# A change to a kernel

A Trainium2 kernel in raw Bass. Each change is traced through the code before it is run; then its result is given, and at the end why.

## The inputs

From the reference program:

~~~python
kernel_name = 'mk_adaln_d1_jaxref_r4_884b7f'
~~~

The reference program's inputs, by name, type and shape:

~~~text
L0_attn_x: float32 [2, 1024, 512]
L0_attn_Wq: float32 [512, 2048]
L0_attn_Wk: float32 [512, 512]
L0_attn_Wv: float32 [512, 512]
L0_attn_Wo: float32 [2048, 512]
L0_ffn_w_gate_up: float32 [4096, 512]
L0_ffn_w_proj: float32 [512, 2048]
L0_c: float32 [2, 512]
L0_wmod: float32 [512, 3072]
~~~

## The kernel

This version passes the check below. Parts that the changes do not touch are left out, as marked.

~~~python
from contextlib import ExitStack
import concourse.bass as bass
import numpy as np
from concourse import mybir
ALU = mybir.AluOpType
ACT = mybir.ActivationFunctionType
AX = mybir.AxisListType
F32 = mybir.dt.float32
F32R = mybir.dt.float32r
BF16 = mybir.dt.bfloat16
P = 128
B, S, E = 2, 1024, 512
T = B * S
H, KVH, D = 32, 8, 64
GQ = H // KVH
HID = 4 * E
QG = 64
CT = E // P
NCH = T // 512
# ... lines 20 to 24 left out
SHIFT, SCALE, GATE = (0, 3), (1, 4), (2, 5)
# ... lines 26 to 33 left out
class Chain:
    def __init__(self, eng, sem, base=0):
        self.eng, self.sem, self.base, self.n = eng, sem, base, 0
    def done(self, ins):
        self.n += 1
        return ins.then_inc(self.sem, 1)
    def wait(self):
        self.eng.wait_ge(self.sem, self.base + self.n)
    def step(self, ins):
        self.done(ins)
        self.wait()
def rsqrt_steps(link, dve, act_sqrt, var, tmp, out):
    act_sqrt()
    link(dve.reciprocal(out, tmp))
    link(dve.tensor_tensor(tmp, out, out, ALU.mult))
# ... lines 49 to 65 stand in the diff
        var = sb("var", [P, 4], F32)
        tmp = sb("tmp", [P, 4], F32)
        rstd = sb("rstd", [P, 4], F32)
# ... lines 69 to 141 stand in the diff
                chain.wait()
                dve.tensor_scalar(var[:], mv[:, :, 1], LN_EPS, None, ALU.add).then_inc(var_ready, 1)
            def normalise(n):
                def root():
                    dve.wait_ge(sqrt_done, n + 1)
                rsqrt_steps(chain.step, dve, root, var[:], tmp[:], rstd[:])
# ... lines 148 to 230 stand in the diff
NT = len(TILES)
PAIRS = 8
LAG = 2
P_RING = 3
S_BANK, T_BANK, O_BANK, X_BANK = 0, 4, 6, 7
ROWS = [(0, 0), (0, 1), (0, 2), (0, 3), (1, 0), (1, 1), (1, 2), (1, 3)]
ROW_AT = [0, 1, 3, 4, 5, 6, 6, 7]
ROW_BANK = [0, 2, 0, 2, 0, 1, 2, 3]
ROW_FREED = [3, 2, 2, 2, 2, 3, 3, 4]
RB = PAIRS * len(ROWS)
ROWS_BEFORE = 8
X_USES = [("kv", 1, 1, 1), ("v", 1, 0, 7), ("qx", 1, 0, 9), ("qx", 1, 1, 14), ("qy", 1, 0, 19), ("qy", 1, 1, 24),
          ("kv", 0, 0, 31), ("kv", 0, 1, 36), ("v", 0, 0, 42), ("qx", 0, 0, 44), ("qx", 0, 1, 49), ("qy", 0, 0, 54),
          ("qy", 0, 1, 59), ("kv", 1, 0, 68)]
X_HERE = 6
LAST_ROW = {("qx", 0): 39, ("qy", 0): 55, ("qx", 1): 7, ("qy", 1): 23}
X_BODY = len(X_USES)
DEN_COLS = 32
UNITS, UNIT_STEPS = 6, 12
UW = 512
# ... lines 251 to 256 stand in the diff
        self.upto = [sum(amounts[:n + 1]) for n in range(len(amounts))]
        self.early = self.per - sum(amounts[:here]) if here is not None else 0
    def await_(self, eng, g, n):
        n, more = n % len(self.upto), n // len(self.upto)
        value = g * self.per + (self.upto[n] + self.early + more * self.per)
        if not (isinstance(value, int) and value <= 0):
            eng.wait_ge(self.sem, value)
WN = GQ * D + 2 * D
def load_weights(sp, wq, wk, wv, w_raw, w_in, g):
    for w, at, n in ((wq, 0, GQ * D), (wk, GQ * D, D), (wv, GQ * D + D, D)):
# ... lines 267 to 278 stand in the diff
        rot_s = sb("rot_s", [P, 2, 512], F32)
        rot_x = sb("rot_x", [P, 2, 512], F32)
        q_hl = sb("q_hl", [P, GQ, S], F32R)
# ... lines 282 to 288 stand in the diff
        rd_all = sb("rd_all", [D, 2, 512], F32)
        negm = sb("negm", [P, len(ROWS)], F32)
# ... lines 291 to 296 left out
        w_hat = sb("w_hat", [P, UW], BF16)
        gsum = sb("gsum", [P, NG], F32)
# ... lines 299 to 306 stand in the diff
        o_shifted = [sem("o_shifted%d" % i) for i in range(2)]
        x_ready, x_used, vt_ready, khi_ready, k_ready, vhi_ready = [sem(n) for n in (
            "x_ready", "x_used", "vt_ready", "khi_ready", "k_ready", "vhi_ready")]
        swapped, rotated, qhi_ready, qlo_ready, q_placed = [[sem("%s%d" % (n, i)) for i in range(2)] for n in (
            "swapped", "rotated", "qhi_ready", "qlo_ready", "q_placed")]
        rd_ready, rd_flipped, rd_out = [sem(n) for n in ("rd_ready", "rd_flipped", "rd_out")]
        rd_in = [sem("rd_in%d" % i) for i in range(2)]
        wf_in, abs_ready, sign_ready, gsum_ready, gscale_ready, above_ready, picked, hat_ready, dif_ready, mag_ready, tern_ready, tern_out = [
            sem("t_" + n) for n in ("in", "abs", "sign", "gsum", "gscale", "above", "picked", "hat", "dif", "mag", "tern", "out")]
        block = ctx.enter_context(nc.Block())
# ... lines 317 to 322 left out
        uses_x, uses_done = [Events(s, [1] * X_BODY, X_HERE) for s in (x_ready, x_used)]
# ... lines 324 to 330 left out
        BUF = [[n for n, x in enumerate(X_USES) if x[0] != "v" and x[2] == buf] for buf in range(2)]
# ... lines 332 to 339 left out
        pairs_rd, pairs_flip = [Events(s, [1] * PAIRS, None) for s in (rd_ready, rd_flipped)]
        pairs_out = Events(rd_out, [64] * PAIRS, None)
        units_in, units_out = [Events(s, [16] * UNITS, None) for s in (wf_in, tern_out)]
        units_abs, units_sign, units_sum, units_scale, units_above, units_picked, units_hat, units_dif, units_mag, units_tern = [
# ... lines 344 to 350 stand in the diff
                self.g, self.low, self.high = g, low, high
            def holds(self, back, first, last):
                return first <= self.low - back and self.high - back <= last
            def rows(self, T, delay):
                out = []
                for r in range(RB):
                    at = r // 8 * 9 + ROW_AT[r % 8] + delay
# ... lines 358 to 382 left out
            def blocks(self, T, delay):
                out = []
                for n in range(2 * PAIRS):
                    end = 9 * (n // 2) + (8 if n % 2 else BIG[n // 2 % 4])
                    for back in range(2):
                        if end + delay - STEPS * back == T and self.holds(back, 0, KVH - 1):
# ... lines 389 to 395 stand in the diff
            for g in range(KVH):
                for T in range(STEPS):
                    step(Body(g, g, g), T)
# ... lines 399 to 432 left out
        def _(sp):
# ... lines 434 to 455 left out
            def save_den(g, n):
                pairs_flip.await_(sp, g, n)
                for b in range(P // DEN_COLS):
                    rows = slice(DEN_COLS * b, DEN_COLS * b + DEN_COLS)
                    sp.dma_start(rden_dram[n % 2, :, rows], rd_turned[rows.start:rows.start + len(ROWS), n % 2, :]).then_inc(rd_out, 16)
            def spread_den(g, n):
                if n % 2 == 0:
                    pairs_out.await_(sp, g, n // 2)
                row = rden_dram[n // 2 % 2, GQ * (n % 2):GQ * (n % 2) + GQ, :].rearrange("(o h) q -> o (h q)", o=1)
                blocks_s.await_(sp, g, n - 2)
                sp.dma_start(rd_all[:, n % 2, :], row.broadcast_to([D, GQ * P])).then_inc(rd_in[n % 2], 16)
            def step(body, T):
# ... lines 468 to 473 left out
                for k in range(2):
                    for g, n in body.pairs(T, 5 + 2 * k):
# ... lines 476 to 492 stand in the diff
                    kv_vt.await_(pe, g, KV.index((n - 1) % X_BODY) - (len(KV) if n == 0 else 0))
            def project(g, n, k):
                kind, unit, part, _ = X_USES[n]
                if k == 0:
                    if n == X_HERE:
                        splits_lo.await_(pe, g, 0)
                    await_x(g, n)
                at = GQ * D if kind == "kv" else part * P
# ... lines 501 to 513 left out
            def turn_values(g, n):
                for t in range(ST):
                    i = pe.transpose(ps[:, X_BANK, t * D:(t + 1) * D], rot_c[D:P, t // 4, t % 4 * P:t % 4 * P + P],
                                     ident[D:P, D:P])
                i.then_inc(x_ready, 1)
# ... lines 519 to 524 stand in the diff
                            kv_lo.await_(pe, g, KV.index(n))
                            kv_hi.await_(pe, g, KV.index(n))
# ... lines 527 to 535 left out
                for k0 in range(0, nk, 512):
                    n = min(512, nk - k0)
                    bank = S_BANK + ROW_BANK[k] + k0 // 512
                    pe.matmul(ps[:, bank, 0:n], q, k_hh[:, unit, k0:k0 + n], start=True, stop=False)
                    ins = pe.matmul(ps[:, bank, 0:n], q, k_l0[:, unit, k0:k0 + n], start=False, stop=(k0 + n < nk))
# ... lines 541 to 546 stand in the diff
                for h in range(GQ):
                    ins = pe.transpose(ps[:, T_BANK + T % 2, h * P:(h + 1) * P],
                                       p_32[:, parity, h, column * P:(column + 1) * P], ident[:])
# ... lines 550 to 555 stand in the diff
                if j == 0:
                    blocks_o.await_(pe, g, block_ - 1)
                tiles_lo.await_(pe, g, T)
# ... lines 559 to 565 stand in the diff
                    turn(g, t)
                for g, t in body.tile(T, LAG):
                    values(g, t)
                for g, n, k in body.uses(T, 1, CT - 1, kinds=("kv", "qx", "qy")):
                    project(g, n, k + 1)
                for g, n, _ in body.uses(T, 0, kinds=("v",)):
                    turn_values(g, n)
                for g, r in body.rows(T, 0):
                    scores(g, r)
                for g, n, k in body.uses(T, 0, kinds=("kv", "qx", "qy")):
                    project(g, n, 0)
            bodies(pe, step)
        @block.scalar
        def _(act):
# ... lines 580 to 586 left out
            def shift(g, n):
                blocks_o.await_(act, g, n)
                act.dma_start(o_low[:, n % 2, :], o_sb[D:P, n % 2, :]).then_inc(o_shifted[n % 2], 16)
# ... lines 590 to 593 left out
            def high(g, T):
                tiles_t.await_(act, g, T)
                tiles_pv.await_(act, g, T - P_RING)
# ... lines 597 to 602 stand in the diff
            def exponentials(g, r):
# ... lines 604 to 606 left out
                s = ps[:, S_BANK:S_BANK + 4, :].rearrange("p b c -> p (b c)")[:, ROW_BANK[k] * 512:ROW_BANK[k] * 512 + nk]
# ... lines 608 to 620 stand in the diff
                    await_buffer(act, g, n)
                    act.copy(rot_c[D:P, buf, :], ps[D:P, X_BANK, :]).then_inc(vt_ready, 1)
                for g, n, _ in body.uses(T, 1, kinds=("v",)):
                    unit = X_USES[n][1]
                    uses_x.await_(act, g, n)
                    tiles_pv.await_(act, g, (36 if unit == 0 else 0) - 1)
                    act.copy(v_hl[:, unit, :, 0:D],
                             ps[:, X_BANK, :].rearrange("p (t d) -> p t d", d=D)).then_inc(vhi_ready, 1)
# ... lines 629 to 636 left out
                for g, n, _ in body.uses(T, 8, kinds=("kv",)):
                    _, unit, part, _ = X_USES[n]
# ... lines 639 to 656 left out
            bodies(act, step)
# ... lines 658 to 664 stand in the diff
                                  ALU.subtract).then_inc(plo_ready, 1)
            def maximum(g, r):
                _, _, i, _, _, k = row_of(r)
# ... lines 668 to 671 left out
            def rotary_products(g, n):
                kind, unit, part, _ = X_USES[n]
                buf = buf_of(n)
                uses_x.await_(dve, g, n)
                rows = D if kind == "kv" else P
# ... lines 677 to 680 left out
                else:
                    out = [r[:, buf, :].rearrange("p (q c) -> p q c", q=2) for r in (rot_c, rot_s)]
                    src = ps[:, X_BANK, :].rearrange("p (q c) -> p q c", q=2)
# ... lines 684 to 690 stand in the diff
                for g, n, _ in body.uses(T, 1, kinds=("v",)):
                    unit = X_USES[n][1]
                    v_high.await_(dve, g, V.index(n))
                    dve.tensor_tensor(v_hl[:, unit, :, D:P], ps[:, X_BANK, :].rearrange("p (t d) -> p t d", d=D),
                                      v_hl[:, unit, :, 0:D].bitcast(F32), ALU.subtract).then_inc(x_used, 1)
                for g, r in body.rows(T, 1):
                    maximum(g, r)
                for g, t in body.tile(T, 0):
# ... lines 699 to 704 stand in the diff
                    pairs_out.await_(dve, g, n - 2)
                    dve.transpose(rd_turned[:, n % 2, :], rd[:, n % 2, :]).then_inc(rd_flipped, 1)
                for g, u in body.units(T, 4):
                    units_abs.await_(dve, g, u)
                    dve.tensor_reduce(gsum[:], w_abs[:].rearrange("p (g e) -> p g e", e=QG), AX.X,
                                      ALU.add).then_inc(gsum_ready, 1)
                for g, u in body.units(T, 5):
                    units_sum.await_(dve, g, u)
                    dve.tensor_scalar(gscale[:], gsum[:], 1.0 / QG, 1e-8, ALU.mult, ALU.max).then_inc(gscale_ready, 1)
# ... lines 714 to 773 left out
HT = HALF // P
# ... lines 775 to 784 left out
        sb = lambda n, s, d: ctx.enter_context(nc.sbuf_tensor(n, s, d))
        sem = lambda n: ctx.enter_context(nc.semaphore(n))
# ... lines 787 to 789 left out
        xt = sb("xt_c", [P, 2, HT, E], F32)
# ... lines 791 to 794 left out
        ps = ctx.enter_context(nc.psum_tensor("ps_c", [P, 2, HT, 512], F32))
# ... lines 796 to 798 left out
        tern_in, ga_in, x_in = [[sem("c_%s%d" % (n, i)) for i in range(2)] for n in ("tern_in", "ga_in", "x_in")]
        o_in = [sem("c_o_in%d" % i) for i in range(O_RING)]
        turned, tern_out, id_ready = [sem("c_" + n) for n in ("turned", "tern_out", "id")]
        block = ctx.enter_context(nc.Block())
# ... lines 803 to 861 left out
            def turn(n, first, unit):
                pe.wait_ge(tern_in[unit % 2], n * (16 * TERNS // 2) + 16 * (unit // 2 + 1))
                if not (first and unit < 2):
                    pe.wait_ge(tern_out, n * TERNS + (unit - 1))
                for j in range(8):
                    i = pe.transpose(ps_t[:, unit % 2, j * P:(j + 1) * P], w_tern[:, unit % 2, j * P:(j + 1) * P], ident_b[:])
                i.then_inc(turned, 1)
# ... lines 869 to 925 left out
        def _(pool):
            pool.memset(free[:], 0.0).then_inc(x2_out[1], 16)
# ... lines 928 to 960 left out
class Rows:
    LN_LINKS = 8 + 5
    def __init__(self, nc, ctx):
        sb = lambda n, s: ctx.enter_context(nc.sbuf_tensor(n, s, F32))
        sem = lambda n: ctx.enter_context(nc.semaphore("d_" + n))
        self.x2, self.xn, self.sums = sb("x2_d", [P, 2, 4, E]), sb("xn_d", [P, 4, E]), sb("x2_c", [P, 2, HT, E])
        self.bst, self.mv = sb("bst_d", [P, 4, 6]), sb("mv_d", [P, 4, 2])
        self.var, self.tmp, self.rstd = [sb(n + "_d", [P, 2, 4]) for n in ("var", "tmp", "rstd")]
        self.x2_in = [sem("x2_in0"), sem("x2_in1")]
        self.link, self.var_ready, self.sqrt_done, self.xn_ready = [sem(n) for n in ("link_ln", "var", "sqrt", "xn")]
# ... lines 971 to 975 left out
    def statistics(self, dve, n, parity, between=None):
        chain = Chain(dve, self.link, n * self.LN_LINKS)
        dve.wait_ge(self.x2_in[parity], self.loads(n, parity))
        for t in range(4):
            chain.done(dve.bn_stats(self.bst[:, t, :], self.x2[:, parity, t, :]))
        chain.wait()
        if between is not None:
            between()
        for t in range(4):
            chain.done(dve.bn_aggr(self.mv[:, t, :], self.bst[:, t, :]))
        chain.wait()
        dve.tensor_scalar(self.var[:, 0], self.mv[:, :, 1], LN_EPS, None, ALU.add).then_inc(self.var_ready, 1)
    def root(self, act, n):
        act.wait_ge(self.var_ready, n + 1)
        act.activation(self.tmp[:, 0], self.var[:, 0], ACT.Sqrt).then_inc(self.sqrt_done, 1)
    def normalise(self, dve, n, parity):
        chain = Chain(dve, self.link, n * self.LN_LINKS + 8)
        rsqrt_steps(chain.step, dve, lambda: dve.wait_ge(self.sqrt_done, n + 1), self.var[:, 0], self.tmp[:, 0], self.rstd[:, 0])
        for t in range(4):
            i = dve.tensor_scalar(self.xn[:, t, :], self.x2[:, parity, t, :], self.mv[:, t, 0:1], self.rstd[:, 0, t:t + 1],
                                  ALU.subtract, ALU.mult)
        i.then_inc(self.xn_ready, 1)
def load_output_weights(sp, wo, wo_raw, wo_in, i):
    sp.dma_start(wo_raw[:, i % 2], wo[2 * i * P:2 * (i + 1) * P, :].rearrange("(k p) n -> p k n", p=P)).then_inc(wo_in[i % 2], 16)
def feed_forward(nc, x2_dram, gates_dram, out, ident, modT, gu_bf, wp_bf, gu_f, wp_f, rows, x2_out):
    with ExitStack() as ctx:
        sb = lambda n, s, d: ctx.enter_context(nc.sbuf_tensor(n, s, d))
        sem = lambda n: ctx.enter_context(nc.semaphore(n))
# ... lines 1004 to 1009 left out
        x2, xn, var, tmp, rstd, xn_ready = rows.x2, rows.xn, rows.var, rows.tmp, rows.rstd, rows.xn_ready
# ... lines 1011 to 1024 left out
        ps = ctx.enter_context(nc.psum_tensor("ps_d", [P, 8, 512], F32))
        Y_BANK, G_BANK = 0, 4
# ... lines 1027 to 1033 left out
        block = ctx.enter_context(nc.Block())
# ... lines 1035 to 1116 left out
        def modulate(act, n):
            act.wait_ge(tr_done, n + 1)
            act.wait_ge(mod_picked, n + 1)
            for k in range(CT):
                act.activation(xn[:, k, :], ps[:, G_BANK + k, :], ACT.Identity,
                               bias=modc[:, 0, k:k + 1], scale=modc[:, 1, k:k + 1]).then_inc(h32_ready, 1)
# ... lines 1123 to 1159 left out
        def _(pool):
            pool.memset(ones[:], 1.0).then_inc(one_ready, 1)
            pool.memset(free[:], 0.0).then_inc(out_done, 16)
            def body(n, parity, first, last):
                for m in range(MT):
                    pool.wait_ge(a_ready, n * MT + (m + 1))
                    if m == 0:
                        if not first:
                            pool.wait_ge(ssq_turned, n)
                        pool.tensor_tensor(ssq[:], a_32[:, 0, :], a_32[:, 0, :], ALU.mult).then_inc(ssq_ready, 1)
                    else:
                        pool.wait_ge(ssq_ready, n * MT + m)
                        pool.tensor_tensor(sq[:], a_32[:, m % 2, :], a_32[:, m % 2, :], ALU.mult).then_inc(sq_ready, 1)
                        pool.wait_ge(sq_ready, n * (MT - 1) + m)
                        pool.tensor_tensor(ssq[:], ssq[:], sq[:], ALU.add).then_inc(ssq_ready, 1)
            chunks(pool, body)
        @block.vector
        def _(dve):
            RMS_LINKS = 5
            def pick_mod(n):
                dve.tensor_copy(modc[:].unsqueeze(1), mod_n[:, bass.ds(n, 1)]).then_inc(mod_picked, 1)
            def statistics(n, parity):
                def between():
                    dve.wait_ge(h32_ready, CT * n)
                    pick_mod(n)
                rows.statistics(dve, n, parity, between)
            def split(n, parity, k):
                dve.wait_ge(h32_ready, n * CT + (k + 1))
                dve.tensor_copy(h_hi[:, parity, k, :], xn[:, k, :]).then_inc(h_split, 1)
                dve.wait_ge(h_split, n * CT + (k + 1))
                dve.tensor_tensor(h_lo[:, parity, k, :], xn[:, k, :], h_hi[:, parity, k, :].bitcast(F32), ALU.subtract).then_inc(h_ready, 1)
# ... lines 1191 to 1214 left out
                def low(m):
                    dve.wait_ge(ahi_ready, n * MT + (m + 1))
                    dve.tensor_tensor(a_lo[:, m % 2, :], a_32[:, m % 2, :], a_hi[:, m % 2, :].bitcast(F32),
                                      ALU.subtract).then_inc(alo_ready, 1)
# ... lines 1219 to 1250 left out
def transformer_block(nc, x, wq, wk, wv, wo, w_gu, w_p, c, wmod, cos_in, sin_in, mask_in, ident_in, out):
    rows = x.rearrange("b s e -> (b s) e")
    out_rows = out.rearrange("b s e -> (b s) e")
    dram = lambda n, s, d: nc.dram_tensor(n, s, d).ap()
    gates_dram = dram("gates", (2, NCH, E), F32)
    attention_out = dram("attention_out", (P + H * D, T), F32)
    ot_dram = attention_out[P:, :]
    rden_dram = dram("reciprocals", (2, len(ROWS), P), F32)
    ternary = dram("ternary", (P + 2 * HID, E), BF16)
    tern_gu = ternary[P:, :]
    tern_p = dram("ternary_down", (P + E, HID), BF16)[P:, :]
    x2_dram = dram("residual", (D + T, E), F32)[D:, :]
    with ExitStack() as outer:
        ident = outer.enter_context(nc.sbuf_tensor("ident", [P, P], F32))
        modT = outer.enter_context(nc.sbuf_tensor("modT", [P, 4, CT, B], F32))
        wo_raw = outer.enter_context(nc.sbuf_tensor("wo_raw", [P, 2, 2, E], F32))
        o_sb = outer.enter_context(nc.sbuf_tensor("o_sb", [P, 2, 512], F32))
        wo_in, o_out, x2_out = [[outer.enter_context(nc.semaphore("%s%d" % (n, i))) for i in range(2)] for n in (
            "c_wo_in", "b_o_out", "c_x2_out")]
        def load_first_weights(sp):
            for i in range(2):
                load_output_weights(sp, wo, wo_raw, wo_in, i)
        with ExitStack() as ctx:
            hT_hi = ctx.enter_context(nc.sbuf_tensor("hT_hi", [P, CT, T], F32R))
            hT_lo = ctx.enter_context(nc.sbuf_tensor("hT_lo", [P, CT, T], F32R))
            w_raw = ctx.enter_context(nc.sbuf_tensor("w_raw", [P, CT, WN], F32))
# ... lines 1277 to 1290 stand in the diff
            wo_lo = sb("wo_lo", [P, KT, E], F32R)
            gu_b = sb("gu_b", [P, CT * 2 * HID], BF16)
# ... lines 1293 to 1309 left out
    arrays.update(in_cos=cos, in_sin=sin, in_mask=np.where(k > q, np.float32(NEG), np.float32(0)).astype(np.float32),
                  in_identity=np.eye(P, dtype=np.float32))
# ... lines 1312 to 1317 left out
~~~

## The check

Each version is built for the chip and then run in the instruction-level simulator with its race detector on. The run must end, and the outputs must be finite and agree with the reference within bounds. A version can fail by a data race, a semaphore race, a deadlock, NaN or inf, wrong values, a read of memory that it has not written, or a refusal by the build. The simulator fills memory that was never written with NaN and refuses most reads of bytes that still belong to an earlier tile.

## Change 1, to the kernel above

~~~diff
--- before.py
+++ after.py
@@ -49,17 +49,40 @@
     link(dve.tensor_tensor(tmp, tmp, var, ALU.mult))
     link(dve.tensor_scalar(tmp, tmp, -0.5, 1.5, ALU.mult, ALU.add))
     link(dve.tensor_tensor(out, out, tmp, ALU.mult))
-def prologue(nc, x, c, wmod, ident_in, gates_dram, ident, modT, hT_hi, hT_lo, prefetch):
+class Vectors:
+    def __init__(self, nc, ctx, p_32):
+        sem = lambda n: ctx.enter_context(nc.semaphore("a_" + n))
+        self.cs = ctx.enter_context(nc.sbuf_tensor("cs", [P, B * CT], F32))
+        self.late = p_32[:].rearrange("p a h c -> p (a h c)")[:, 0:CT * 4 * E].rearrange("p (k v e) -> p k v e", k=CT, v=4)
+        self.late_in, self.late_done, self.late_rows, self.late_turned, self.modT_late = [sem(n) for n in (
+            "late_in", "late_mm", "late_rows", "late_turned", "modT_late")]
+        self.gate_copied, self.gate_link, self.gates_done, self.gates_out = [sem(n) for n in ("gcopied", "glink", "gates", "gout")]
+    def product(self, pe, out, wm, v):
+        for kc in range(CT):
+            i = pe.matmul(out, self.cs[:].rearrange("p (b k) -> p k b", b=B)[:, kc, :], wm[:, kc, v, :],
+                          start=(kc == 0), stop=(kc == CT - 1))
+        return i
+    def turn(self, pe, bank, row, ident):
+        for k in range(CT):
+            i = pe.transpose(bank[:, k * B:(k + 1) * B], row[:, k * P:(k + 1) * P], ident[0:B, 0:B])
+        return i
+def split_weights(act, w_raw, w_hi, k_scaled, whi_ready, scaled, before=None):
+    k_cols = w_raw[:, :, GQ * D:GQ * D + D]
+    act.activation(k_cols, k_cols, ACT.Copy, scale=D ** -0.5).then_inc(k_scaled, 1)
+    act.wait_ge(k_scaled, scaled)
+    if before is not None:
+        before()
+    act.copy(w_hi[:], w_raw[:]).then_inc(whi_ready, 1)
+def prologue(nc, x, c, wmod, ident_in, ident, modT, hT_hi, hT_lo, vectors, load_first, load_tables, w_in, w_raw, w_hi, w_lo,
+             k_scaled, whi_ready, w_ready):
     with ExitStack() as ctx:
         sb = lambda n, s, d: ctx.enter_context(nc.sbuf_tensor(n, s, d))
         sem = lambda n: ctx.enter_context(nc.semaphore(n))
         c_rows = sb("c_rows", [B * CT, P], F32)
         cs_rows = sb("cs_rows", [B * CT, P], F32)
-        cs = sb("cs", [P, B * CT], F32)
-        wm = sb("wm", [P, CT, 6, E], F32)
-        graw = sb("graw", [B, 2, E], F32)
-        gsgn = sb("gsgn", [B, 2, E], F32)
-        xt = sb("xt", [P, 2, 4, E], F32)
+        wm = sb("wm", [P, CT, 2, E], F32)
+        m_rows = sb("m_rows", [B, 2, E], F32)
+        xt = sb("xt", [P, NCH, 4, E], F32)
         xn = sb("xn", [P, 2, 4, E], F32)
         bst = sb("bst", [P, 4, 6], F32)
         mv = sb("mv", [P, 4, 2], F32)
@@ -69,73 +92,94 @@
         h32 = sb("h32", [P, CT, 512], F32)
         ps = ctx.enter_context(nc.psum_tensor("ps_a", [P, 8, 512], F32))
         H_RING, MOD_BANK, C_BANK = 6, 6, 7
-        LAYERS = [(SHIFT[n], SCALE[n]) for n in range(2)]
+        ROOT_AT = (0, 0, 1)
+        cs = vectors.cs
         c_in, id_in = sem("a_c_in"), sem("a_id_in")
-        x_in = [sem("a_x_in0"), sem("a_x_in1")]
+        x_in = [sem("a_x_in%d" % n) for n in range(NCH)]
         wm_in = [sem("a_wm_in0"), sem("a_wm_in1")]
-        gate_in = sem("a_gate_in")
         silu_done, c_turned, cs_ready = sem("a_silu"), sem("a_cT"), sem("a_cs")
-        mod_done, gates_mm, modT_done, gates_done, gates_out = (
-            sem("a_mod"), sem("a_gmm"), sem("a_modT"), sem("a_gates"), sem("a_gout"))
-        graw_copied = sem("a_graw")
+        mod_done, row_ready, mod_turned, modT_done = sem("a_mod"), sem("a_row"), sem("a_modturned"), sem("a_modT")
         link_dve, var_ready, sqrt_done = sem("a_link"), sem("a_var"), sem("a_sqrt")
-        xn_ready, tr_done, h_ready, split_done = sem("a_xn"), sem("a_tr"), sem("a_h"), sem("a_split")
+        xn_ready, tr_done, h_ready, h32_done, split_done = sem("a_xn"), sem("a_tr"), sem("a_h"), sem("a_h32"), sem("a_split")
         block = ctx.enter_context(nc.Block())
-        def modulate(act, n):
+        def cols_of(n):
+            return slice(512 * n, 512 * n + 512)
+        def mod_of(n, k):
             b = n * B // NCH
-            cols = slice(512 * n, 512 * n + 512)
-            if n == 0:
-                act.wait_ge(modT_done, 2)
-            for k in range(CT):
-                act.wait_ge(tr_done, CT * n + k + 1)
-                if n:
-                    act.wait_ge(split_done, CT * (n - 1) + k + 1)
-                bias, scale = modT[:, 0, k, b:b + 1], modT[:, 1, k, b:b + 1]
-                h = ps[:, (CT * n + k) % H_RING, :]
-                act.activation(h32[:, k, :], h, ACT.Identity, bias=bias, scale=scale)
-                act.activation(hT_hi[:, k, cols], h, ACT.Identity, bias=bias, scale=scale).then_inc(h_ready, 1)
+            return modT[:, 0, k, b:b + 1], modT[:, 1, k, b:b + 1]
+        def low(eng, n, k, done):
+            return eng.tensor_tensor(hT_lo[:, k, cols_of(n)], h32[:, k, :], hT_hi[:, k, cols_of(n)].bitcast(F32),
+                                     ALU.subtract).then_inc(done, 1)
         @block.sync
         def _(sp):
             sp.dma_start(c_rows[:], c.rearrange("b (k p) -> (b k) p", p=P)).then_inc(c_in, 16)
             sp.dma_start(ident[:], ident_in).then_inc(id_in, 16)
             wm_v = wmod.rearrange("(k p) (v e) -> p k v e", p=P, e=E)
             def load_x(n):
-                if n >= 2:
-                    sp.wait_ge(xn_ready, n - 1)
-                sp.dma_start(xt[:, n % 2], x[n * 512:(n + 1) * 512, :].rearrange("(t p) e -> p t e", p=P)).then_inc(x_in[n % 2], 16)
-            def load_mod(places, done):
-                for place in places:
-                    sp.dma_start(wm[:, :, place, :], wm_v[:, :, place, :]).then_inc(done, 16)
-            load_mod(LAYERS[0], wm_in[0])
+                sp.dma_start(xt[:, n], x[n * 512:(n + 1) * 512, :].rearrange("(t p) e -> p t e", p=P)).then_inc(x_in[n], 16)
+            sp.dma_start(wm[:, :, 0, :], wm_v[:, :, SHIFT[0], :]).then_inc(wm_in[0], 16)
             load_x(0)
-            load_x(1)
-            load_mod(LAYERS[1], wm_in[1])
-            load_mod(GATE, gate_in)
-            load_x(2)
-            load_x(3)
-            prefetch(sp)
-            sp.wait_ge(gates_done, 1)
-            for v in range(2):
-                for n in range(NCH):
-                    sp.dma_start(gates_dram[v, n:n + 1, :], graw[n * B // NCH:n * B // NCH + 1, v, :]).then_inc(gates_out, 16)
-            sp.wait_ge(gates_out, 16 * 2 * NCH)
+            sp.dma_start(wm[:, :, 1, :], wm_v[:, :, SCALE[0], :]).then_inc(wm_in[1], 16)
+            load_first(sp)
+            for n in range(1, NCH):
+                load_x(n)
+            load_tables(sp)
+            for v, place in enumerate((SHIFT[1], SCALE[1], GATE[0], GATE[1])):
+                sp.dma_start(vectors.late[:, :, v, :], wm_v[:, :, place, :]).then_inc(vectors.late_in, 16)
         @block.scalar
         def _(act):
+            def root(n):
+                act.wait_ge(var_ready, n + 1)
+                act.activation(tmp[:], var[:], ACT.Sqrt).then_inc(sqrt_done, 1)
+            def mod_row(v):
+                act.wait_ge(mod_done, v + 1)
+                act.copy(m_rows[:, v, :], ps[0:B, MOD_BANK + v, :]).then_inc(row_ready, 1)
+            def mod_columns(v):
+                act.wait_ge(mod_turned, v + 1)
+                act.activation(modT[:, v].rearrange("p k b -> p (k b)"), ps[:, MOD_BANK + v, 0:CT * B], ACT.Identity,
+                               bias=float(v)).then_inc(modT_done, 1)
+            def modulate(n, k):
+                act.wait_ge(tr_done, CT * n + k + 1)
+                shift, scale = mod_of(n, k)
+                h = ps[:, (CT * n + k) % H_RING, :]
+                if n < NCH - 1:
+                    if n:
+                        act.wait_ge(split_done, CT * (n - 1) + k + 1)
+                    act.activation(h32[:, k, :], h, ACT.Identity, bias=shift, scale=scale)
+                act.activation(hT_hi[:, k, cols_of(n)], h, ACT.Identity, bias=shift, scale=scale).then_inc(h_ready, 1)
             act.wait_ge(c_in, 16)
             act.activation(cs_rows[:], c_rows[:], ACT.Silu).then_inc(silu_done, 1)
+            mod_row(0)
+            root(0)
+            act.wait_ge(w_in, 48)
+            split_weights(act, w_raw, w_hi, k_scaled, whi_ready, 1)
+            mod_row(1)
+            mod_columns(0)
+            mod_columns(1)
+            act.wait_ge(modT_done, 2)
             for n in range(NCH):
-                act.wait_ge(var_ready, n + 1)
-                act.activation(tmp[:], var[:], ACT.Sqrt).then_inc(sqrt_done, 1)
-                if n:
-                    modulate(act, n - 1)
-            modulate(act, NCH - 1)
+                for k in range(CT):
+                    modulate(n, k)
+                    if n < NCH - 1 and k == ROOT_AT[n]:
+                        root(n + 1)
+        @block.gpsimd
+        def _(pool):
+            pool.wait_ge(whi_ready, 1)
+            pool.tensor_tensor(w_lo[:], w_raw[:], w_hi[:].bitcast(F32), ALU.subtract).then_inc(w_ready, 1)
+            for n in range(NCH - 1):
+                for k in range(CT):
+                    pool.wait_ge(h_ready, CT * n + k + 1)
+                    low(pool, n, k, split_done)
+            for k in range(0, CT, 2):
+                pool.wait_ge(h32_done, k + 1)
+                low(pool, NCH - 1, k, split_done)
         @block.vector
         def _(dve):
             chain = Chain(dve, link_dve)
             def statistics(n):
-                dve.wait_ge(x_in[n % 2], 16 * (n // 2 + 1))
+                dve.wait_ge(x_in[n], 16)
                 for t in range(4):
-                    chain.done(dve.bn_stats(bst[:, t, :], xt[:, n % 2, t, :]))
+                    chain.done(dve.bn_stats(bst[:, t, :], xt[:, n, t, :]))
                 chain.wait()
                 for t in range(4):
                     chain.done(dve.bn_aggr(mv[:, t, :], bst[:, t, :]))
@@ -148,83 +192,49 @@
                 if n >= 2:
                     dve.wait_ge(tr_done, CT * (n - 1))
                 for t in range(4):
-                    i = dve.tensor_scalar(xn[:, n % 2, t, :], xt[:, n % 2, t, :], mv[:, t, 0:1], rstd[:, t:t + 1],
+                    i = dve.tensor_scalar(xn[:, n % 2, t, :], xt[:, n, t, :], mv[:, t, 0:1], rstd[:, t:t + 1],
                                           ALU.subtract, ALU.mult)
                 i.then_inc(xn_ready, 1)
-            def split(n):
-                cols = slice(512 * n, 512 * n + 512)
-                for k in range(CT):
-                    dve.wait_ge(h_ready, CT * n + k + 1)
-                    dve.tensor_tensor(hT_lo[:, k, cols], h32[:, k, :], hT_hi[:, k, cols].bitcast(F32),
-                                      ALU.subtract).then_inc(split_done, 1)
-            def mod_vectors(layer):
-                m = ps[:, MOD_BANK, 0:2 * CT * B].rearrange("p (v k b) -> p v k b", v=2, k=CT)
-                dve.wait_ge(mod_done, layer + 1)
-                dve.tensor_copy(modT[:, 2 * layer], m[:, 0]).then_inc(modT_done, 1)
-                dve.tensor_scalar(modT[:, 2 * layer + 1], m[:, 1], 1.0, None, ALU.add).then_inc(modT_done, 1)
+            def last_h(k):
+                n = NCH - 1
+                dve.wait_ge(split_done, CT * (n - 1) + k + 1)
+                dve.wait_ge(h_ready, CT * n + k + 1)
+                shift, scale = mod_of(n, k)
+                dve.tensor_scalar(h32[:, k, :], ps[:, (CT * n + k) % H_RING, :], scale, shift, ALU.mult, ALU.add).then_inc(h32_done, 1)
             dve.wait_ge(c_turned, 1)
             dve.tensor_copy(cs[:], ps[:, C_BANK, 0:B * CT]).then_inc(cs_ready, 1)
-            statistics(0)
-            normalise(0)
-            statistics(1)
-            mod_vectors(0)
-            normalise(1)
-            split(0)
-            statistics(2)
-            normalise(2)
-            split(1)
-            mod_vectors(1)
-            statistics(3)
-            normalise(3)
-            split(2)
-            split(3)
-            dve.wait_ge(gates_mm, 2)
-            dve.tensor_copy(graw[:], ps[0:B, 6:8, :]).then_inc(graw_copied, 1)
-            dve.wait_ge(graw_copied, 1)
-            chain.step(dve.tensor_scalar(gsgn[:], graw[:], 0.0, 2.0, ALU.is_ge, ALU.mult))
-            chain.step(dve.tensor_scalar(gsgn[:], gsgn[:], -1.0, None, ALU.add))
-            chain.step(dve.tensor_tensor(graw[:], graw[:], gsgn[:], ALU.mult))
-            dve.scalar_tensor_tensor(out=graw[:], in0=graw[:], scalar=0.25, in1=gsgn[:], op0=ALU.max,
-                                     op1=ALU.mult).then_inc(gates_done, 1)
+            for n in range(NCH):
+                statistics(n)
+                normalise(n)
+            for k in range(CT):
+                last_h(k)
+                if k % 2:
+                    dve.wait_ge(h32_done, k + 1)
+                    low(dve, NCH - 1, k, link_dve)
         @block.tensor
         def _(pe):
-            def transposes(n):
-                pe.wait_ge(xn_ready, n + 1)
-                for k in range(CT):
-                    if CT * n + k >= H_RING:
-                        pe.wait_ge(h_ready, CT * n + k - H_RING + 1)
-                    for t in range(4):
-                        i = pe.transpose(ps[:, (CT * n + k) % H_RING, t * P:(t + 1) * P], xn[:, n % 2, t, k * P:(k + 1) * P], ident[:])
-                    i.then_inc(tr_done, 1)
-            def mod_products(layer):
-                pe.wait_ge(wm_in[layer], 32)
-                for v, place in enumerate(LAYERS[layer]):
-                    for k in range(CT):
-                        col = (v * CT + k) * B
-                        for kc in range(CT):
-                            i = pe.matmul(ps[:, MOD_BANK, col:col + B], wm[:, kc, place, k * P:(k + 1) * P],
-                                          cs[:].rearrange("p (b k) -> p k b", b=B)[:, kc, :], start=(kc == 0), stop=(kc == CT - 1))
-                i.then_inc(mod_done, 1)
-            def gate_product(v):
-                pe.wait_ge(gate_in, 32)
-                for kc in range(CT):
-                    i = pe.matmul(ps[0:B, 6 + v, :], cs[:].rearrange("p (b k) -> p k b", b=B)[:, kc, :], wm[:, kc, GATE[v], :],
-                                  start=(kc == 0), stop=(kc == CT - 1))
-                i.then_inc(gates_mm, 1)
+            def transposes(n, k):
+                if k == 0:
+                    pe.wait_ge(xn_ready, n + 1)
+                if CT * n + k >= H_RING:
+                    pe.wait_ge(h_ready, CT * n + k - H_RING + 1)
+                for t in range(4):
+                    i = pe.transpose(ps[:, (CT * n + k) % H_RING, t * P:(t + 1) * P], xn[:, n % 2, t, k * P:(k + 1) * P], ident[:])
+                i.then_inc(tr_done, 1)
             pe.wait_ge(id_in, 16)
             pe.wait_ge(silu_done, 1)
             pe.transpose(ps[:, C_BANK, 0:B * CT], cs_rows[:], ident[0:B * CT, 0:B * CT]).then_inc(c_turned, 1)
             pe.wait_ge(cs_ready, 1)
-            mod_products(0)
-            transposes(0)
-            transposes(1)
-            pe.wait_ge(modT_done, 2)
-            mod_products(1)
-            transposes(2)
-            pe.wait_ge(modT_done, 4)
-            gate_product(0)
-            transposes(3)
-            gate_product(1)
+            for v in range(2):
+                pe.wait_ge(wm_in[v], 16)
+                vectors.product(pe, ps[0:B, MOD_BANK + v, :], wm, v).then_inc(mod_done, 1)
+            transposes(0, 0)
+            for v in range(2):
+                pe.wait_ge(row_ready, v + 1)
+                vectors.turn(pe, ps[:, MOD_BANK + v, :], m_rows[:, v, :], ident).then_inc(mod_turned, 1)
+            for n in range(NCH):
+                for k in range(1 if n == 0 else 0, CT):
+                    transposes(n, k)
 STEPS = 72
 BIG = [7, 6, 5, 4]
 TILES = [(p, i, j) for p in range(4) for i in (BIG[p], 7 - BIG[p]) for j in range(i + 1)]
@@ -251,6 +261,8 @@
 NG = UW // QG
 START = 28
 W_HIGH, W_LOW, W_LOAD, WO_LOAD = 28, 29, 2, 4
+LATE_AT, LATE_TURN = (35, 41, 53, 58), 48
+GATE_STEPS, GATE_STORE = 59, 66
 class Events:
     def __init__(self, sem, amounts, here):
         self.sem, self.per = sem, sum(amounts)
@@ -267,12 +279,11 @@
         src = w.rearrange("(k p) (g n) -> g p k n", p=P, g=KVH)
         sp.dma_start(w_raw[:, :, at:at + n], src[bass.ds(g, 1)].rearrange("g p k n -> (g p) k n")).then_inc(w_in, 16)
 def attention(nc, wq, wk, wv, w_gu, w_p, consts_in, w_in, w_raw, cos, sin, mask, ident, hT_hi, hT_lo, ot_dram, rden_dram,
-              tern_gu, tern_p, o_sb, o_out, load_first_weights):
+              tern_gu, tern_p, o_sb, o_out, load_first_weights,
+              w_hi, w_lo, p_32, k_scaled, whi_ready, w_ready, vectors, modT, gates_dram):
     with ExitStack() as ctx:
         sb = lambda n, s, d: ctx.enter_context(nc.sbuf_tensor(n, s, d))
         sem = lambda n: ctx.enter_context(nc.semaphore("b_" + n))
-        w_hi = sb("w_hi", [P, CT, WN], F32R)
-        w_lo = sb("w_lo", [P, CT, WN], F32R)
         ident_b = sb("ident_b16", [P, P], BF16)
         mask_b = sb("mask_b16", [P, P], BF16)
         rot_c = sb("rot_c", [P, 2, 512], F32)
@@ -282,7 +293,6 @@
         k_hh = sb("k_hh", [P, B, S], F32R)
         k_l0 = sb("k_l0", [P, B, S], F32R)
         v_hl = sb("v_hl", [P, B, ST, P], F32R)
-        p_32 = sb("p_32", [P, 2, GQ, 9 * P], F32)
         p_hi = sb("p_hi", [P, P_RING, 512], F32R)
         p_lo = sb("p_lo", [P, P_RING, 512], F32R)
         o_low = sb("o_low", [D, 2, 512], F32)
@@ -299,8 +309,7 @@
         gscale = sb("gscale", [P, NG], BF16)
         above = sb("above", [P, NG], F32)
         ps = ctx.enter_context(nc.psum_tensor("ps_b", [P, 8, 512], F32))
-        consts_ready, pads_ready, k_scaled, whi_ready, w_ready = [sem(n) for n in (
-            "consts_ready", "pads_ready", "k_scaled", "whi_ready", "w_ready")]
+        consts_ready, pads_ready = [sem(n) for n in ("consts_ready", "pads_ready")]
         s_ready, max_ready, p_ready, t_ready, phi_ready, plo_ready, pv_done = [sem(n) for n in (
             "s_ready", "max_ready", "p_ready", "t_ready", "phi_ready", "plo_ready", "pv_done")]
         o_copied, o_added, o_scaled = sem("o_copied"), sem("o_added"), sem("o_scaled")
@@ -344,7 +353,7 @@
             Events(s, [1] * UNITS, None) for s in (abs_ready, sign_ready, gsum_ready, gscale_ready, above_ready, picked, hat_ready,
                                                    dif_ready, mag_ready, tern_ready)]
         splits_in = Events(w_in, [48], 0)
-        splits_scaled, splits_hi, splits_lo = [Events(s, [1], 0) for s in (k_scaled, whi_ready, w_ready)]
+        splits_hi, splits_lo = [Events(s, [1], 0) for s in (whi_ready, w_ready)]
         half = [slice(0, D), slice(D, P)]
         class Body:
             def __init__(self, g, low, high):
@@ -389,7 +398,9 @@
                             out.append((self.g - back if back else self.g, n))
                 return out
             def split(self, T, at):
-                return T == at and self.holds(0, -1, KVH - 2)
+                return T == at and self.holds(0, 0, KVH - 2)
+            def before(self, T, at):
+                return T == at and self.g < 0
         def bodies(eng, step):
             for T in range(START, STEPS):
                 step(Body(-1, -1, -1), T)
@@ -476,17 +487,22 @@
                         spread_den(g, 2 * n + k)
                 for g, n in body.blocks(T, LAG + 5):
                     store(g, n)
+                if body.before(T, GATE_STORE):
+                    sp.wait_ge(vectors.gates_done, 1)
+                    for v in range(2):
+                        for n in range(NCH):
+                            b = n * B // NCH
+                            sp.dma_start(gates_dram[v, n:n + 1, :], o_sb[b:b + 1, v, :]).then_inc(vectors.gates_out, 16)
                 if T == WO_LOAD and body.holds(0, KVH - 1, KVH - 1):
                     load_first_weights(sp)
                 if T == W_LOAD and body.holds(0, 0, KVH - 2):
                     sp.wait_ge(w_ready, body.g + 1)
                     load_weights(sp, wq, wk, wv, w_raw, w_in, body.g + 1)
             bodies(sp, step)
+            sp.wait_ge(vectors.gates_out, 16 * 2 * NCH)
             sp.wait_ge(tern_out, 16 * UNITS * KVH)
         @block.tensor
         def _(pe):
-            pe.wait_ge(consts_ready, 2)
-            pe.wait_ge(pads_ready, 2)
             def await_x(g, n):
                 uses_done.await_(pe, g, n - 1)
                 if X_USES[n - 1][0] == "kv":
@@ -519,6 +535,9 @@
             def scores(g, r):
                 unit, _, i, h, _, k = row_of(r)
                 first = (r // 8 + 1) % 4
+                if g < 0 and r == RB - 8:
+                    pe.wait_ge(consts_ready, 2)
+                    pe.wait_ge(pads_ready, 1)
                 if k == 0 and first == 0:
                     for n in ([7, 9, 10] if unit == 0 else [0, 2, 3]):
                         if X_USES[n][0] == "kv":
@@ -541,6 +560,8 @@
                 pe.matmul(ps[:, bank, n - P:n], mask_b[:], ident_b[:], start=False, stop=True).then_inc(s_ready, 1)
             def turn(g, T):
                 unit, parity, i, j, column, block_ = tile_of(T)
+                if g == 0 and T == 0:
+                    pe.wait_ge(vectors.gate_copied, 1)
                 if j == 0:
                     rows_p.await_(pe, g, 8 * (T // 9) - 8 + (3 if i >= 4 else 7))
                 tiles_lo.await_(pe, g, T - 2)
@@ -550,6 +571,8 @@
                 ins.then_inc(t_ready, 1)
             def values(g, T):
                 unit, parity, i, j, column, block_ = tile_of(T)
+                if g == 0 and T == 0:
+                    pe.wait_ge(vectors.modT_late, 2)
                 if T % NT == 0:
                     n = V[1] if unit == 0 else V[0]
                     uses_done.await_(pe, g, n - (X_BODY if unit == 0 else 0))
@@ -559,7 +582,20 @@
                 pe.matmul(ps[:, O_BANK, :], v_hl[:, unit, j, :], p_hi[:, T % P_RING, :], start=(j == 0), stop=False)
                 pe.matmul(ps[:, O_BANK, :], v_hl[:, unit, j, :], p_lo[:, T % P_RING, :], start=False,
                           stop=(j == i)).then_inc(pv_done, 1)
+            def late_product(v):
+                if v == 0:
+                    pe.wait_ge(vectors.late_in, 64)
+                if v >= 2:
+                    pe.wait_ge(vectors.late_rows, v - 1)
+                vectors.product(pe, ps[0:B, T_BANK + v % 2, :], vectors.late, v).then_inc(vectors.late_done, 1)
             def step(body, T):
+                for v in range(4):
+                    if body.before(T, LATE_AT[v]):
+                        late_product(v)
+                if body.before(T, LATE_TURN):
+                    for v in range(2):
+                        pe.wait_ge(vectors.late_rows, v + 1)
+                        vectors.turn(pe, ps[:, O_BANK, v * CT * B:(v + 1) * CT * B], rd_all[0:B, v, :], ident).then_inc(vectors.late_turned, 1)
                 for g, n, _ in body.uses(T, 0, kinds=("v",)):
                     await_x(g, n)
                 for g, t in body.tile(T, 0):
@@ -597,6 +633,8 @@
                 act.copy(p_hi[:, T % P_RING, :], ps[:, T_BANK + T % 2, :]).then_inc(phi_ready, 1)
             def copy_out(g, n):
                 pair, small = divmod(n, 2)
+                if g == 0 and n == 0:
+                    act.wait_ge(vectors.gates_out, 16 * 2 * NCH)
                 tiles_pv.await_(act, g, 9 * pair + (8 if small else BIG[pair % 4]))
                 blocks_out[n % 2].await_(act, g, n // 2 - 1)
                 act.copy(o_sb[:, n % 2, :], ps[:, O_BANK, :]).then_inc(o_copied, 1)
@@ -608,13 +646,18 @@
                 act.activation(p_32[:, parity, h, column * P:column * P + nk], s, ACT.Exp, bias=negm[:, k:k + 1], scale=1.0,
                                accum_out=den[:, parity, k:k + 1]).then_inc(p_ready, 1)
             def step(body, T):
+                for v in range(2):
+                    if body.before(T, LATE_AT[v] + 1):
+                        act.wait_ge(vectors.late_done, v + 1)
+                        act.copy(rd_all[0:B, v, :], ps[0:B, T_BANK + v, :]).then_inc(vectors.late_rows, 1)
+                if body.before(T, LATE_TURN + 1):
+                    act.wait_ge(vectors.late_turned, 2)
+                    for v in range(2):
+                        act.activation(modT[:, 2 + v].rearrange("p k b -> p (k b)"), ps[:, O_BANK, v * CT * B:(v + 1) * CT * B],
+                                       ACT.Identity, bias=float(v)).then_inc(vectors.modT_late, 1)
                 if body.split(T, W_HIGH):
                     splits_in.await_(act, body.g, 0)
-                    k_cols = w_raw[:, :, GQ * D:GQ * D + D]
-                    act.activation(k_cols, k_cols, ACT.Copy, scale=D ** -0.5).then_inc(k_scaled, 1)
-                    splits_scaled.await_(act, body.g, 0)
-                    uses_x.await_(act, body.g, X_HERE - 1)
-                    act.copy(w_hi[:], w_raw[:]).then_inc(whi_ready, 1)
+                    split_weights(act, w_raw, w_hi, k_scaled, whi_ready, body.g + 2, lambda: uses_x.await_(act, body.g, X_HERE - 1))
                 for g, n, _ in body.uses(T, 4, kinds=("kv",)):
                     buf = buf_of(n)
                     uses_x.await_(act, g, n)
@@ -658,7 +701,6 @@
         @block.vector
         def _(dve):
             dve.wait_ge(consts_in, 48)
-            dve.wait_ge(pads_ready, 2)
             def low(g, T):
                 tiles_hi.await_(dve, g, T)
                 dve.tensor_tensor(p_lo[:, T % P_RING, :], ps[:, T_BANK + T % 2, :], p_hi[:, T % P_RING, :].bitcast(F32),
@@ -684,7 +726,25 @@
                     by = [quarters(t[:], kind) for t in (cos, sin)]
                 dve.tensor_tensor(out[0], src, by[0], ALU.mult)
                 dve.tensor_tensor(out[1], src, by[1], ALU.mult).then_inc(x_used, 1)
+            graw, gsgn, gate_chain = o_sb[0:B], o_low[0:B], Chain(dve, vectors.gate_link)
+            def gate_step(n):
+                if n == 0:
+                    dve.wait_ge(vectors.late_done, 4)
+                    dve.tensor_copy(graw, ps[0:B, T_BANK:T_BANK + 2, :]).then_inc(vectors.gate_copied, 1)
+                    dve.wait_ge(vectors.gate_copied, 1)
+                elif n == 1:
+                    gate_chain.step(dve.tensor_scalar(gsgn, graw, 0.0, 2.0, ALU.is_ge, ALU.mult))
+                elif n == 2:
+                    gate_chain.step(dve.tensor_scalar(gsgn, gsgn, -1.0, None, ALU.add))
+                elif n == 3:
+                    gate_chain.step(dve.tensor_tensor(graw, graw, gsgn, ALU.mult))
+                else:
+                    dve.scalar_tensor_tensor(out=graw, in0=graw, scalar=0.25, in1=gsgn, op0=ALU.max,
+                                             op1=ALU.mult).then_inc(vectors.gates_done, 1)
             def step(body, T):
+                for n in range(5):
+                    if body.before(T, GATE_STEPS + n):
+                        gate_step(n)
                 for g, n, _ in body.uses(T, 4, kinds=("kv", "qx", "qy")):
                     await_buffer(dve, g, n)
                     rotary_products(g, n)
@@ -699,6 +759,8 @@
                     low(g, t)
                 for g, n in body.pairs(T, 0):
                     rows_p.await_(dve, g, 8 * n - 1)
+                    if g == 0 and n == 0:
+                        dve.wait_ge(pads_ready, 2)
                     dve.reciprocal(rd[:, n % 2, 0:len(ROWS)], den[:, n % 2, :]).then_inc(rd_ready, 1)
                 for g, n in body.pairs(T, 1):
                     pairs_rd.await_(dve, g, n)
@@ -1277,14 +1339,22 @@
             cos = ctx.enter_context(nc.sbuf_tensor("cos", [P, S], F32))
             sin = ctx.enter_context(nc.sbuf_tensor("sin", [P, S], F32))
             mask = ctx.enter_context(nc.sbuf_tensor("mask", [P, P], F32))
-            consts_in, w_in = ctx.enter_context(nc.semaphore("b_consts_in")), ctx.enter_context(nc.semaphore("b_w_in"))
-            def prefetch(sp):
+            w_hi = ctx.enter_context(nc.sbuf_tensor("w_hi", [P, CT, WN], F32R))
+            w_lo = ctx.enter_context(nc.sbuf_tensor("w_lo", [P, CT, WN], F32R))
+            p_32 = ctx.enter_context(nc.sbuf_tensor("p_32", [P, 2, GQ, 9 * P], F32))
+            consts_in, w_in, k_scaled, whi_ready, w_ready = [ctx.enter_context(nc.semaphore("b_" + n)) for n in (
+                "consts_in", "w_in", "k_scaled", "whi_ready", "w_ready")]
+            vectors = Vectors(nc, ctx, p_32)
+            def load_first(sp):
                 load_weights(sp, wq, wk, wv, w_raw, w_in, 0)
+            def load_tables(sp):
                 for dst, src in ((cos, cos_in), (sin, sin_in), (mask, mask_in)):
                     sp.dma_start(dst[:], src).then_inc(consts_in, 16)
-            prologue(nc, rows, c, wmod, ident_in, gates_dram, ident, modT, hT_hi, hT_lo, prefetch)
+            prologue(nc, rows, c, wmod, ident_in, ident, modT, hT_hi, hT_lo, vectors, load_first, load_tables, w_in, w_raw, w_hi, w_lo,
+                     k_scaled, whi_ready, w_ready)
             attention(nc, wq, wk, wv, w_gu, w_p, consts_in, w_in, w_raw, cos, sin, mask, ident, hT_hi, hT_lo, ot_dram,
-                      rden_dram, tern_gu, tern_p, o_sb, o_out, load_first_weights)
+                      rden_dram, tern_gu, tern_p, o_sb, o_out, load_first_weights,
+                      w_hi, w_lo, p_32, k_scaled, whi_ready, w_ready, vectors, modT, gates_dram)
         ffn_rows = Rows(nc, outer)
         with ExitStack() as ctx:
             sb = lambda n, s, d: ctx.enter_context(nc.sbuf_tensor(n, s, d))
~~~

### Trace

**Step 1. Inventory.**
- `Vectors` is new: `cs`, a `late` view over `p_32`, ten semaphores, `product` and `turn`. `split_weights` is factored out.
- Prologue: `wm` shrinks to two vectors, `m_rows` is added, `xt` grows to four chunks. `graw`/`gsgn` go. Banks 6 and 7 carry the mod rows. Pool now makes `w_lo` and most of `hT_lo`. DVE makes `h32` for the last chunk.
- Constants `LATE_AT`, `LATE_TURN`, `GATE_STEPS`, `GATE_STORE`.
- Attention: `w_hi`, `w_lo`, `p_32` and three semaphores come from outside. `split` no longer holds for g = -1. Late products use banks 4 and 5, the turn uses bank 6, rows use `rd_all`, gates use `o_sb`/`o_low`. Waits on `consts_ready` and `pads_ready` move.
- Top level: allocations and the arguments of the calls.

**Step 2. Mod vectors in the prologue.** PE waits `cs_ready`, so DVE has read bank 7 (`C_BANK`) before product 1 writes it. Product v: lhsT is [128, 2], rhs `wm[:, kc, v, :]` is [128, 512], output [2, 512] in bank 6+v. `mod_row(v)` waits `mod_done` v+1 and increments `row_ready`. `turn` waits `row_ready` v+1 before writing columns 0:8 of the same bank. The columns come out as (k b), matching `modT[:, v]` as "p (k b)". The bias `float(v)` gives scale + 1, as the old add of 1.0 did. `act.wait_ge(modT_done, 2)` covers the RAW on `modT`.

**Step 3. Can the prologue deadlock?** ACT: row 0, root 0, `w_in` 48, row 1, columns, then modulate. PE: product 0, product 1, transposes(0,0), turns. transposes(0,0) needs `xn_ready` 1, hence `sqrt_done` 1, which ACT gives before needing any turn. The 48 is three loads of 16. root(1) follows modulate(0,0) and needs `var_ready` 2, free after normalise(0). root(2) follows modulate(1,0); its `var_ready` 3 needs only normalise(1). root(3) follows modulate(2,1); normalise(2) needs `tr_done` 4, passed long before. modulate(1,0) needs `split_done` 1 from Pool, which needs only `whi_ready` 1 and `h_ready` 1. There is no cycle.

**Step 4. The h ring and h32.** Index 6 (n=1, k=2) waits `h_ready` 1 and reuses bank 0, after both ACT reads of index 0. For n=3 DVE also reads banks 0..3 (indices 12..15); would PE overwrite them? The last index is 15, so nothing rewrites those banks. `last_h` waits `h_ready` 12+k+1, so ACT has finished with that bank: no collision. It overwrites `h32[:, k]` after `split_done` 8+k+1, Pool's read for n=2. Pool takes k=0 and 2 after `h32_done` 1 and 3. DVE takes k=1 and 3 after 2 and 4. All four slices of `hT_lo` are written. The increment of `link_dve` by `low` meets no later chain wait. Pool touches SBUF only, so the rule that GpSimd has no PSUM access holds. DVE's multiply then add may round differently from ACT's affine, a difference of the fp32 last bit.

**Step 5. Statistics buffers.** `xt[:, n]` has its own slot and semaphore. `xn[:, n % 2]` is reused at n=2 after `tr_done` 4 and at n=3 after 8. `tmp` is rewritten by root(n+1) only after `var_ready` n+2, later than the awaited chain of normalise(n).

**Step 6. Split counts.** `Events(s, [1], 0)` has early = 1, so g waits for g+2. The prologue supplies 1, matching g = -1. Body 0 makes the second; `split_weights` waits `k_scaled` 0+2 = 2. `splits_in` at g=0 is 48+48 = 96, met by the load at T=2, which waits `w_ready` 1. Every count agrees. The DVE line that uses `W_LOW` is left out; through `body.split` it skips g = -1 too.

**Step 7. The late view over `p_32`.** It takes 4·4·512 = 8192 of 9216 elements. PE waits `late_in` 64, four loads. Does an exponential overwrite it early? The rows of body -1 are 56..63, at T = 63 and later, while the last product is at T = 58. The exponential follows `s_ready` of a later PE matmul, and the Trainium skill's tensor engine page states that matmuls start and complete in program order. The overwrite is therefore ordered.

**Step 8. Late banks.** Product 0 writes bank 4 at 35, ACT copies at 36. Product 1 writes bank 5 at 41, copied at 42. Product 2 waits `late_rows` 1, product 3 waits 2. DVE waits `late_done` 4, copies both banks and raises `gate_copied`; PE's first `turn` at g=0 waits on it. Bank 6: turns at 48, ACT at 49, and `values` at g=0, T=0 waits `modT_late` 2. Each wait names an earlier step of another engine, so none closes a cycle. Vectors 0 and 1 are shift and scale of layer 1, going into `modT` 2 and 3; 2 and 3 are the gates.

**Step 9. Borrowed `rd_all`, `o_sb`, `o_low`.** `spread_den` first writes `rd_all` behind `rd_out`, hence behind scores at 63, hence behind the PE turns at 48. The gate steps run on DVE at 59..63 with `gate_copied` and `gate_chain` links between dependent ops. SP at 66 waits `gates_done`, then stores eight rows. `copy_out` at g=0, n=0 waits `gates_out` 128 before writing `o_sb`, and `o_low` is loaded only from that later `o_sb`. SP ends with the same wait, so `gates_dram` is complete.

**Step 10. Moved pad waits.** PE waits `consts_ready` 2 and `pads_ready` 1 at its first scores row (g < 0, r = 56), the first use of `mask_b`, `ident_b` and `k_l0`. DVE waits `pads_ready` 2 before the first write of `rd`. Is the first pad increment the one for `k_l0`? Those memsets are left out. This stays a residual risk, not a finding.

**Step 11. Space.** Outer level: 12928 + 65536 + 6144 + 8704 + 12288 + 36864 + 32 = 142496 bytes. Prologue: 1024 + 16384 + 4096 + 32768 + 16384 + 176 + 8192 = 79024. The sum is 221520, above 208 KiB (212992) and under 224 KiB (229376). Does the 16 KiB scratch bind? In the passing version the printed attention tensors reach 216704 at the least (the same outer set without `cs`, plus ident and mask 512, rotary 12288, `q_hl` 16384, k and v 24576, `p_hi`/`p_lo` 12288, `o_low` and `rd_all` 8192), with more left out. That kernel builds, so 212992 is not its limit. The new sum stays 7856 bytes under 229376.

**Step 12. Weighing.** No printed line gives a fault. The riskiest new access is the exponential's write over `late`, closed by `s_ready` of scores that PE issues after product 3. What remains open is the order of the left-out pad memsets and the exact space limit. The forecast is a pass.

Verdict before the run: it passes the check (chance of passing: 79 in 100).

### Result

The version passed the check. It also gave the right result on a Trainium2 chip.

## Why change 1 passed

A near version failed with a data race:

~~~text
PsumBankConflict: PSUM bank conflict (core 0): Activation READ(ps_b) and the earlier PE WRITE(ps_b) both use PSUM bank 6, partitions 0-31, and nothing orders them: the earlier instruction is PE instruction #141 and engine Activation is only synchronized with PE instructions through #137.
Prior Instruction I-2173 :  PE Matmult out=[dt.float32@ps_b_set+3086:[[4096, 128], [1, 2]]] in=[dt.float32@ident_set:[[128, 2], [1, 2]], dt.float32@rd_all_set+896:[[1024, 2], [1, 128]]] start_tensor_calc=True stop_tensor_calc=True is_transpose=True tile_size=(32, 128) tile_position=(0, 0)  update:S[a_late_turned]++1
[cut]
~~~

From that version to this one:

~~~diff
--- before.py
+++ after.py
@@ -652,6 +652,6 @@
                         act.copy(rd_all[0:B, v, :], ps[0:B, T_BANK + v, :]).then_inc(vectors.late_rows, 1)
                 if body.before(T, LATE_TURN + 1):
+                    act.wait_ge(vectors.late_turned, 2)
                     for v in range(2):
-                        act.wait_ge(vectors.late_turned, v + 1)
                         act.activation(modT[:, 2 + v].rearrange("p k b -> p (k b)"), ps[:, O_BANK, v * CT * B:(v + 1) * CT * B],
                                        ACT.Identity, bias=float(v)).then_inc(vectors.modT_late, 1)
~~~

The most delicate place is bank 6, `O_BANK`, at `LATE_TURN`. PE turns both late rows into it: v=0 fills columns 0:8, v=1 columns 8:16. ACT then reads both halves into `modT`. The columns are disjoint, but the bank and partitions are shared. The PSUM skill page states that two engines may not access one bank and quadrant at the same time, even at different addresses, so the semaphore must guard the bank.

`act.wait_ge(vectors.late_turned, 2)` does this: both turns are complete before ACT's first read.

The near version waited `v + 1` inside the loop, so the v=0 read needed only the first turn. Its message fits. The output offset 3086 is 6·512 + 14, which is v=1, k=3, the last of four transposes and the one that increments `late_turned`. ACT was synchronized through PE #137, four instructions before #141, so likely the last transpose of the first turn. The second turn was unordered against ACT's read.

In the prologue `mod_columns` may wait `v + 1`, because there each vector has its own bank, `MOD_BANK + v`.

No chip run of the near version is shown. The skill page measured such overlaps on trn2 as a collision error, with mostly wrong read data.

The trace in hindsight. The forecast was right, but no step closed the deciding risk. Step 8 says only "turns at 48, ACT at 49" and checks `modT_late`; it never asks whether ACT's v=0 read may meet PE's v=1 turn in bank 6, and never quotes the wait for 2. Step 12 named another access as riskiest.

False: step 1, "ten semaphores"; `Vectors` creates nine, five late and four gate.

Step 6 guessed at the left-out DVE line. Step 7's rows 56..63 rest on the left-out end of `rows`, though `r == RB - 8` fits. Step 10 left the pad memsets open. The result settles that open doubt for the simulator, and shows that step 11's 221520 bytes per partition fit the build.

To carry over. When an ACT loop reads slices that PE writes in turn, check whether the slices share a PSUM bank and quadrant. If they do, and nothing else orders PE's later writes there behind the reads, the first read must wait for PE's last write there, not merely for its own slice.
